# A change to a kernel

A Trainium2 kernel in Tile. Each change is traced through the code before it is run; then its result is given, and at the end why.

## The inputs

The reference program's inputs, by name, type and shape:

~~~text
L0_attn_x: float32 [4, 512, 1024]
L0_attn_w_qkv: float32 [1536, 1024]
L0_attn_b_qkv: float32 [1536]
L0_attn_w_o: float32 [1024, 1024]
L0_attn_b_o: float32 [1024]
L0_ffn_gate_w: float32 [8, 1024]
L0_ffn_base_w: float32 [1024, 1024]
L0_ffn_base_b: float32 [1024]
L0_ffn_lora_A: float32 [8, 16, 1024]
L0_ffn_lora_B: float32 [8, 1024, 16]
~~~

## The kernel

This version passes the check below. Parts that the changes do not touch are left out, as marked.

~~~python
import heapq
import math
from contextlib import ExitStack
from functools import partial
import concourse.bass as bass
import concourse.tile as tile
from concourse import mybir
from concourse.masks import make_causal_mask, make_identity
from concourse._compat import with_exitstack
F32 = mybir.dt.float32
AF = mybir.ActivationFunctionType
ALU = mybir.AluOpType
AX = mybir.AxisListType
P = 128
HEADS, KV_HEADS, HD = 32, 8, 32
GROUP = HEADS // KV_HEADS
E, R = 8, 16
LORA_SCALE = 2.0
EPS = 1e-5
MASKED = -1e30
QUADS = P // HD
SIGNAL = 0.1
FILL = 0.3
TILING = 0.4
PAIRED = 0.55
SAFE = 0.6
class Task:
    def __init__(self, at=None):
        self.at, self.then = at, []
    def finish(self, at):
        self.at = at
        then, self.then = self.then, []
        for f in then:
            f()
class Slots:
    def __init__(self, n):
        self.free, self.queue = [0.0] * n, []
    def take(self):
        task = Task()
        if self.free and not self.queue:
            task.finish(heapq.heappop(self.free))
        else:
            self.queue.append(task)
        return task
    def give(self, at):
        if self.queue:
            self.queue.pop(0).finish(at)
        else:
            heapq.heappush(self.free, at)
class Op:
    def __init__(self, urgent, **on):
        self.urgent, self.on = urgent, on
        self.ready = self.seq = self.resume = None
class Step:
    def __init__(self, us, issue, needs=(), bank=False, soon=()):
        self.us, self.issue, self.needs = us, issue, list(needs) + list(soon)
        self.tiled = False
        self.bank, self.soon = bank, soon
        self.done = Task()
class Order:
    ENGINES = ("dve", "act", "pool", "sp")
    def __init__(self, banks):
        self.now = self.at = 0.0
        self.free = dict.fromkeys(self.ENGINES, 0.0)
        self.waiting = {e: [] for e in self.ENGINES}
        self.seq = 0
        self.banks = banks
    def start(self, chain, at=0.0):
        task = Task()
        self._go_on(chain, task, at)
        return task
    def _go_on(self, chain, task, at):
        outer, self.at = self.at, at
        self._goes_on(chain, task, at)
        self.at = outer
    def _goes_on(self, chain, task, at):
# ... lines 77 to 85 left out
        elif isinstance(what, float):
            self._go_on(chain, task, at + what)
        else:
            tasks = [what] if isinstance(what, Task) else what
            left = [t for t in tasks if t.at is None]
            if not left:
# ... lines 92 to 94 left out
            def one_more():
                count[0] -= 1
                if not count[0]:
                    self._go_on(chain, task, max([at] + [t.at for t in tasks]))
# ... lines 99 to 120 left out
    def run(self, until):
        while True:
            what = self._next()
            if what is None or what[0] > until:
                return
            start, e, op = what
            for other in op.on:
                self.waiting[other].remove(op)
            us, issue = op.on[e]
            issue()
            self.free[e] = start + us
            op.resume(start + us + SIGNAL)
    def _ready(self, step):
        at = 0.0
        for t in step.needs:
            if t.at is None:
                return None
            at = max(at, t.at)
        if step.bank:
            if not self.banks.free:
                return None
            at = max(at, self.banks.free[0])
        return at
    def _take(self, step):
        if step.bank:
            heapq.heappop(self.banks.free)
        step.issue()
    def _is_ready(self, step):
        at = self._ready(step)
        return at is not None and at <= self.now
    def _comes(self, step):
        return all(t.at is not None for t in step.needs if t not in step.soon)
    def _choice(self, scores, values, lanes):
        later, ready, last = [], [], []
        score = scores[0] if scores else None
        value = values[0] if values and values[0].tiled else None
        waiting = []
        if score is not None and value is not None:
# ... lines 159 to 162 left out
        for lane in lanes:
# ... lines 164 to 167 left out
            if at <= self.now:
                if any(lane is w for w in waiting):
                    last.append(lane)
                elif at + SAFE <= self.now:
                    return lane, None
                else:
                    ready.append(lane)
        if ready or last:
# ... lines 176 to 220 left out
):
    nc = tc.nc
    NT, D = x.shape
    S = rope.shape[0]
    NQ = S // P
    ND = D // P
    NH = D // 512
    T = NT // P
    QKV = w_qkv.shape[1]
    KVD = KV_HEADS * HD
    NKT = KVD // P
    GL = E + E * R
    PSUM = bass.MemoryType.PSUM
    QSCALE = 1.0 / math.sqrt(HD)
    BANKS, SOFT, RING = 4, 8, 16
    const = ctx.enter_context(tc.tile_pool(name="const", bufs=1))
    xpool = ctx.enter_context(tc.tile_pool(name="xpool", bufs=1))
    acts = ctx.enter_context(tc.tile_pool(name="acts", bufs=2))
    ropes = ctx.enter_context(tc.tile_pool(name="ropes", bufs=1))
    qpool = ctx.enter_context(tc.tile_pool(name="qpool", bufs=8))
    kvpool = ctx.enter_context(tc.tile_pool(name="kvpool", bufs=3))
    soft = ctx.enter_context(tc.tile_pool(name="soft", bufs=SOFT))
    weights = ctx.enter_context(tc.tile_pool(name="weights", bufs=RING))
    small = ctx.enter_context(tc.tile_pool(name="small", bufs=2))
    ps_sc = ctx.enter_context(tc.tile_pool(name="ps_sc", bufs=1, space=PSUM))
    ps = ctx.enter_context(tc.tile_pool(name="ps", bufs=BANKS, space=PSUM))
    dram = ctx.enter_context(tc.tile_pool(name="dram", bufs=1, space=bass.MemoryType.DRAM))
# ... lines 248 to 253 left out
    order = Order(banks)
    start = order.start
    def dve(us, urgent, issue):
        return Op(urgent, dve=(us, issue))
    def act(us, urgent, issue):
        return Op(urgent, act=(us, issue))
    def pool(us, urgent, issue):
        return Op(urgent, pool=(us, issue))
    def sp(us, issue, urgent=0):
        return Op(urgent, sp=(us, issue))
    def copy(n, out, in_):
        return Op(
            0,
            act=(0.15 + n * 0.00085, lambda: nc.scalar.copy(out(), in_())),
            dve=(0.15 + n * 0.00105, lambda: nc.vector.tensor_copy(out(), in_())),
        )
    def combine(urgent, out, in0, in1, op, engines=("dve", "pool")):
        def issue(engine):
            engine.tensor_tensor(out=out(), in0=in0(), in1=in1(), op=op)
        on = {"dve": (0.68, partial(issue, nc.vector)), "pool": (1.3, partial(issue, nc.gpsimd))}
        return Op(urgent, **{e: on[e] for e in engines})
    ident = const.tile([P, P], F32, name="ident")
    make_identity(nc, ident)
    cmask = const.tile([P, P], F32, name="cmask")
    make_causal_mask(nc, cmask, MASKED)
    earlier = const.tile([P, E, E], F32, name="earlier")
    nc.gpsimd.memset(earlier, 1.0)
    nc.gpsimd.affine_select(
        out=earlier,
        in_=earlier,
        compare_op=ALU.is_gt,
        fill=0.0,
        base=0,
        pattern=[[1, E], [-1, E]],
        channel_multiplier=0,
    )
    neg_half = const.tile([P, 1], F32, name="neg_half")
    nc.gpsimd.memset(neg_half, -0.5)
    wkv_sb = const.tile([P, ND, 2 * KVD], F32, name="wkv_sb")
    rope_sb = const.tile([P, NQ, 2, HD], F32, name="rope_sb")
    bqkv_sb = const.tile([P, QKV], F32, name="bqkv_sb")
    bo_sb = const.tile([P, D], F32, name="bo_sb")
    wgl_sb = const.tile([P, ND, GL], F32, name="wgl_sb")
    wlora_sb = const.tile([P, D], F32, name="wlora_sb")
    bbase_sb = const.tile([P, D], F32, name="bbase_sb")
    LANDS = 2.0
    RATE = 370.0
    loaded = {}
    def load(name, kb, out, in_):
        loaded[name] = Task()
        return name, kb, out, in_
    def loads(what):
        def lands(name):
            yield LANDS
            loaded[name].finish(order.at)
        for name, kb, out, in_ in what:
            yield sp(kb / RATE, lambda: nc.sync.dma_start(out=out, in_=in_))
            start(lands(name), order.at)
    plain = {"q": w_qkv, "o": w_o, "f": w_base}
    mixed = {name: dram.tile([D, D], F32, name=f"mixed_{name}") for name in plain}
    has_mixed = {(name, c): Task() for name in plain for c in range(ND // 2)}
    biases = {
        "q": bqkv_sb,
        "o": bo_sb,
        "f": bbase_sb,
    }
    bias_steps = {name: const.tile([P, 512], F32, name=f"bias_step_{name}") for name in plain}
    has_bias = {name: Task() for name in plain}
    def mix(chunks):
        lo, hi = slice(0, 512), slice(512, D)
        for name, c in [(name, c) for name in plain for c in chunks]:
            w = plain[name]
            a_rows, b_rows = (slice((k + c) * P, (k + c + 1) * P) for k in (0, ND // 2))
            pair = []
            for rows in (a_rows, b_rows):
                yield w_slots.take()
                def bring():
                    pair.append(
                        xpool.tile([P, D], F32, tag="wide", bufs=4, name=f"mix_{name}_{c}")
                    )
                    nc.sync.dma_start(out=pair[-1], in_=w[rows, :D])
                yield sp(P * D * 4 / 1024 / RATE, bring, 1)
            yield LANDS
            a, b = pair
            for out, in0, in1 in (
                (a[:, lo], a[:, hi], a[:, lo]),
                (a[:, hi], b[:, hi], a[:, hi]),
                (b[:, hi], b[:, hi], a[:, lo]),
                (b[:, lo], b[:, lo], b[:, hi]),
            ):
                yield combine(4, lambda: out, lambda: in0, lambda: in1, ALU.subtract)
            for rows, t in ((a_rows, a), (b_rows, b)):
                yield sp(
                    P * D * 4 / 1024 / RATE,
                    lambda: nc.sync.dma_start(out=mixed[name][rows, :], in_=t),
                    1,
                )
            yield LANDS
            has_mixed[name, c].finish(order.at)
            for _ in pair:
                w_slots.give(order.at)
    def bias_step(name):
        yield loaded["b", name]
        b = biases[name]
        yield combine(
            4, lambda: bias_steps[name], lambda: b[:, 512:D], lambda: b[:, :512], ALU.subtract
        )
        has_bias[name].finish(order.at)
    class Piece:
        def __init__(self, in_, after, uses):
            self.in_, self.after, self.left, self.here = in_, after, uses, Task()
        def used(self, done):
            yield done
            self.left -= 1
            if not self.left:
                piece_slots.give(order.at)
    pieces = []
    def block(name, of, h, k, uses=1):
        new = []
        for c in range(ND // 2):
            at = (h * ND // 2 + c) * P
            after = has_mixed[name, c] if of is mixed else Task(0.0)
            new.append(Piece(of[name][at : at + P, k * 512 : (k + 1) * 512], after, uses))
        pieces.extend(new)
        return new
    def bring_pieces():
        def lands(piece):
            yield LANDS
            piece.here.finish(order.at)
        for k, piece in enumerate(pieces):
            yield piece.after
            yield piece_slots.take()
            def issue():
                piece.sb = weights.tile([P, 512], F32, tag="piece", name=f"piece_{k}")
                nc.sync.dma_start(out=piece.sb, in_=piece.in_)
            yield sp(P * 512 * 4 / 1024 / RATE, issue)
            start(lands(piece), order.at)
    class Norm:
        def __init__(self, name, urgent):
            self.name, self.urgent = name, urgent
            self.stats = None
        def half(self, src, h):
            if self.stats is None:
                self.stats = small.tile(
                    [P, NH, 6], F32, tag="stats", bufs=4, name=f"stats_{self.name}"
                )
            cols = slice(h * 512, (h + 1) * 512)
            yield dve(
                0.69,
                self.urgent,
                lambda: nc.vector.bn_stats(out=self.stats[:, h, :], in_=src()[:, cols]),
            )
        def scale(self):
            name = self.name
            def aggr():
                self.mv = small.tile([P, 2], F32, tag="mv", bufs=4, name=f"mv_{name}")
                nc.vector.bn_aggr(out=self.mv, in_=self.stats)
            def eps():
                self.veps = small.tile([P, 1], F32, tag="veps", bufs=4, name=f"veps_{name}")
                nc.vector.tensor_scalar_add(self.veps, self.mv[:, 1:2], EPS)
            def root():
                self.rstd = small.tile([P, 1], F32, tag="rstd", bufs=4, name=f"rstd_{name}")
                nc.gpsimd.tensor_tensor(out=self.rstd, in0=self.veps, in1=neg_half, op=ALU.pow)
# ... lines 417 to 419 left out
        def apply(self, dst, src, h):
            cols = slice(h * 512, (h + 1) * 512)
            yield dve(
                0.7,
                self.urgent,
                lambda: nc.vector.tensor_scalar(
# ... lines 426 to 428 left out
                    self.rstd,
                    ALU.subtract,
                    ALU.mult,
                ),
            )
    def add_half(y, z, h, urgent, either=False):
        cols = slice(h * 512, (h + 1) * 512)
        engines = ("dve", "pool") if either else ("pool",)
        yield combine(
            urgent, lambda: y()[:, cols], lambda: y()[:, cols], lambda: z()[:, cols], ALU.add, engines
        )
    def transposes(dst, src, halves, name, slot):
        steps, ready = [], []
        for h in range(NH):
            ready.append(Task())
            def issue(h=h):
                pt = ps.tile([P, 4, P], F32, tag="ps", name=f"pt_{name}_{h}")
                for c in range(4):
                    at = (4 * h + c) * P
                    nc.tensor.transpose(pt[:, c, :], src()[:, at : at + P], ident)
                def end():
                    yield step.done
                    yield copy(512, lambda: dst()[:, 4 * h : 4 * h + 4, :], lambda: pt)
                    banks.give(order.at)
                    ready[h].finish(order.at)
                step = steps_of[h]
                start(end(), order.now)
# ... lines 456 to 458 left out
    def project(lhsT, w, n, name, needs, take):
        acc = []
        steps = []
        def issue(c):
            if not acc:
                acc.append(ps.tile([P, 512], F32, tag="ps", name=f"acc_{name}"))
            last = c == len(needs) - 1
            nc.tensor.matmul(
                acc[0][:, :n], lhsT=lhsT(c), rhs=w(c), start=(c == 0), stop=last
            )
            if last:
                start(take(acc[0], steps_of[c].done), order.now)
        for c in range(len(needs)):
            us = 0.858 if n == 512 else 0.24
            steps.append(Step(us, partial(issue, c), needs[c], bank=(c == 0)))
        steps_of = list(steps)
        return steps
    def with_pieces(used, steps):
        for piece, step in zip(used, steps):
            start(piece.used(step.done))
        return steps
    def whole(name, tok_name, k, lhsT, ready, take, room, used=None, more=None):
        used = used or block(name, plain, 0, k) + block(name, plain, 1, k)
        needs = [[ready[c // 4], used[c].here] for c in range(ND)]
        needs[0] += room
        if more:
            needs.append(more[2])
        return with_pieces(
            used,
            project(
                lambda c: lhsT()[:, c, :] if c < ND else more[0](),
                lambda c: used[c].sb if c < ND else more[1],
                512,
                f"{name}_{tok_name}_{k}",
# ... lines 493 to 497 left out
    def seven(name, pair_name, tiles, ready, out, room, ended, free, more=None):
        a, b = tiles
        H = ND // 2
# ... lines 501 to 503 left out
        def part(k):
            return lambda: s[k]
        before = parts_taken[-1]
        parts_taken.append(Task())
        def parts(taken):
            yield before
            for k, in0, in1, op, wants in (
                (1, of_b[0], of_b[1], ALU.add, ready[1]),
                (2, part(1), of_a[0], ALU.subtract, ready[0][:1]),
                (3, of_a[0], of_b[0], ALU.subtract, []),
                (4, of_a[1], part(2), ALU.subtract, ready[0][1:]),
            ):
                yield wants
                yield part_slots.take()
                s[k] = acts.tile([P, H, P], F32, tag="part", bufs=4, name=f"s{k}_{name}_{pair_name}")
                yield combine(2, part(k), in0, in1, op)
                has_s[k].finish(order.at)
            taken.finish(order.at)
# ... lines 522 to 525 left out
        blocks = (
            (of_a[0], ready[0][0], plain, 0, 0),
            (part(2), has_s[2], mixed, 1, 1),
            (of_a[1], ready[0][1], plain, 1, 0),
            (part(1), has_s[1], mixed, 0, 0),
            (part(4), has_s[4], plain, 1, 1),
            (part(3), has_s[3], mixed, 0, 1),
            (of_b[1], ready[1][1], mixed, 1, 0),
# ... lines 534 to 545 left out
        def take(k, acc, when):
            in1, to, then = ends[k]
            yield when
            if k in releases:
                part_slots.give(order.at)
            if k == 2:
                free(0, order.at)
            if k == 6:
                free(1, order.at)
            if k:
                yield done[k - 1]
            if k == 0 or k == 3:
                yield has_bias[name]
            yield dve(0.69, 0, lambda: nc.vector.tensor_add(to(), acc, in1()))
            banks.give(order.at)
            if then is not None:
                into, what = then
                yield combine(1, into, into, what, ALU.add)
            done[k].finish(order.at)
            if k in finished:
                start(ended(*finished[k]), order.at)
        steps = []
        for k, (lhs, wants, of, h, half) in enumerate(blocks):
            used = block(name, of, h, half)
            needs = [[wants, piece.here] for piece in used]
            if not k:
                needs[0] += room
            extra = more[k] if more and k in more else None
            if extra:
                needs.append(extra[2])
            def lhsT(c, lhs=lhs, extra=extra):
                return lhs()[:, c, :] if c < H else extra[0]()
            def w(c, used=used, extra=extra):
                return used[c].sb if c < H else extra[1]
            steps += with_pieces(
                used,
# ... lines 582 to 584 left out
    def rotate(raw, n, i, name):
        nh, half = n // HD, HD // 2
        yield turn_slots.take()
        turn = ropes.tile([P, 512], F32, tag="turn", name=f"turn_{name}")
        raw3, turn3 = (a[:, :n].rearrange("p (h d) -> p h d", d=HD) for a in (raw, turn))
        for a, b in ((0, half), (half, 0)):
            sin = rope_sb[:, i, 1, a : a + half].unsqueeze(1).to_broadcast([P, nh, half])
            yield dve(
                0.1 + n * 0.00065,
                2,
                lambda: nc.vector.tensor_tensor(
                    out=turn3[:, :, a : a + half],
                    in0=raw3[:, :, b : b + half],
                    in1=sin,
                    op=ALU.mult,
# ... lines 600 to 613 left out
    def new_raw(name):
        return ropes.tile([P, 512], F32, tag="raw", bufs=6, name=f"raw_{name}")
    class Sequence:
        def __init__(self, b):
            self.kT = [None] * NKT
            self.kT_taken = [kT_slots.take() for _ in range(NKT)]
            self.has_k, self.v, self.has_v = {}, {}, {}
            self.b = b
            self.left = [NQ * GROUP] * NKT
            self.left_v = NQ * ND
        def k_tile(self, kt):
            if self.kT[kt] is None:
                self.kT[kt] = kvpool.tile([P, S], F32, tag="kT", name=f"kT_{self.b}_{kt}")
            return self.kT[kt]
    class Tokens:
        def __init__(self, t):
            self.t, self.i = t, t % NQ
            self.qT, self.has_q = {}, [Task() for _ in range(NH)]
            self.has_y, self.h_half = Task(), [Task() for _ in range(NH)]
            self.aT, self.has_aT = None, [Task() for _ in range(ND)]
            self.aT_taken, self.hT_taken, self.w_taken = Task(), Task(), Task()
            self.low_done = Task()
            self.q_left = [GROUP] * NH
            self.seq = None
    class Job:
        def __init__(self, tok, name, has_k=True, has_q=True):
            self.tok, self.name, self.has_k, self.has_q = tok, name, has_k, has_q
            self.issued, self.in_x = Task(), [Task() for _ in range(NH)]
            self.xn = self.tile = None
            self.left = has_k + has_q
        def xnT(self):
            if self.tile is None:
                self.tile = acts.tile([P, ND, P], F32, tag="xnT", name=f"T_xn_{self.name}")
            return self.tile
        def read(self, at):
            self.left -= 1
            if not self.left:
                xnT_slots.give(at)
    tokens = [Tokens(t) for t in range(T)]
    first = T - NQ
    line = tokens[:first] + tokens[first + 1 :] + [tokens[first]]
# ... lines 655 to 657 left out
    for n, tok in enumerate(line):
        tok.before = line[n - 1] if n else None
        tok.last = n == T - 1
    pairs = [line[n : n + 2] for n in range(0, T, 2)]
    def load_x(job):
        yield xa_slots.take()
        if job is not jobs[0]:
            yield has_wk
        rows = slice(job.tok.t * P, (job.tok.t + 1) * P)
        job.xn = xpool.tile([P, D], F32, tag="xa", bufs=1, name=f"xa_{job.name}")
        def lands(h):
            yield LANDS
            job.in_x[h].finish(order.at)
# ... lines 671 to 678 left out
    def load_y(tok):
        yield y_slots.take()
        yield has_rest
        def issue():
            tok.y = xpool.tile([P, D], F32, tag="y", bufs=2, name=f"y_{tok.t}")
            nc.sync.dma_start(out=tok.y, in_=x[tok.t * P : (tok.t + 1) * P, :])
        yield sp(P * D * 4 / 1024 / RATE, issue)
        yield LANDS
        tok.has_y.finish(order.at)
    def normed_x(job):
        norm = Norm(f"1_{job.name}", 3)
        halves = [Task() for _ in range(NH)]
        def normed():
            for h in range(NH):
                yield job.in_x[h]
                yield from norm.half(lambda: job.xn, h)
            yield from norm.scale()
            for h in range(NH):
                yield from norm.apply(lambda: job.xn, lambda: job.xn, h)
                halves[h].finish(order.at)
        start(normed())
        taken = Task()
        def take_slot():
            yield halves[0]
            yield xnT_slots.take()
            taken.finish(order.at)
        start(take_slot())
        turns, job.ready = transposes(job.xnT, lambda: job.xn, halves, f"xn_{job.name}", taken)
        def free_x():
            yield [s.done for s in turns]
            xa_slots.give(order.at)
        start(free_x())
        return turns
    def keys_values(job):
        tok, seq = job.tok, job.tok.seq
        t, i = tok.t, tok.i
        raw, has_raw, k_ready = [], Task(), Task()
        def take_raw():
            yield [job.ready[0]] + seq.kT_taken
            yield v_slots.take()
            yield raw_slots.take()
            has_raw.finish(order.at)
        start(take_raw())
        def take(acc, done):
            yield done
            job.read(order.at)
            def v_issue():
                seq.v[i] = kvpool.tile([P, KVD], F32, tag="v", bufs=6, name=f"v_{t}")
                nc.vector.tensor_add(
                    seq.v[i], acc[:, KVD : 2 * KVD], bqkv_sb[:, D + KVD : D + 2 * KVD]
                )
            yield dve(0.41, 0, v_issue)
            seq.has_v[i].finish(order.at)
            raw.append(new_raw(f"k_{t}"))
            yield dve(
                0.1 + KVD * 0.00115,
                0,
                lambda: nc.vector.tensor_add(
                    raw[0][:, :KVD], acc[:, :KVD], bqkv_sb[:, D : D + KVD]
                ),
            )
            banks.give(order.at)
            yield from rotate(raw[0], KVD, i, f"k_{t}")
            k_ready.finish(order.at)
        def turn_k():
            pt = ps.tile([P, 4, P], F32, tag="ps", name=f"pt_k_{t}")
            for kt in range(NKT):
                nc.tensor.transpose(pt[:, kt, :], raw[0][:, kt * P : (kt + 1) * P], ident)
            def end():
                yield step_k.done
                raw_slots.give(order.at)
                for kt in range(NKT):
                    yield copy(
                        P,
                        lambda: seq.k_tile(kt)[:, i * P : (i + 1) * P],
                        lambda: pt[:, kt, :],
                    )
                banks.give(order.at)
                seq.has_k[i].finish(order.at)
            start(end(), order.now)
        step_k = Step(0.23, turn_k, [k_ready], bank=True)
        needs = [[job.ready[c // 4], loaded["kv", c]] for c in range(ND)]
        needs[0] += [has_raw, loaded["b", "q"]]
        products = project(
# ... lines 763 to 765 left out
    def queries(pair, used=None):
        raw, q_ready, steps_q = {}, {}, {}
        def take_room():
            yield q_job[pair[0]].ready[0]
            for _ in range(NH * len(pair)):
                yield qT_slots.take()
                yield raw_slots.take()
            has_room.finish(order.at)
        has_room = Task()
        start(take_room())
        def out(k, h):
            if (k, h) not in raw:
                raw[k, h] = new_raw(f"q_{pair[k].t}_{h}")
            return raw[k, h]
        def ended(k, h):
            yield from rotate(raw[k, h], 512, pair[k].i, f"q_{pair[k].t}_{h}")
            q_ready[k, h].finish(order.at)
        def turn_q(k, h):
            tok = pair[k]
            pt = ps.tile([P, 4, P], F32, tag="ps", name=f"pt_q_{tok.t}_{h}")
            for c in range(4):
                nc.tensor.transpose(pt[:, c, :], raw[k, h][:, c * P : (c + 1) * P], ident)
            def end():
                yield steps_q[k, h].done
                raw_slots.give(order.at)
                tok.qT[h] = qpool.tile([P, 4, P], F32, tag="qT", name=f"qT_{tok.t}_{h}")
                yield act(
                    0.6, 0, lambda: nc.scalar.activation(tok.qT[h], pt, AF.Copy, scale=QSCALE)
                )
                banks.give(order.at)
                tok.has_q[h].finish(order.at)
            start(end(), order.now)
        for k, h in [(0, 0), (0, 1), (1, 0), (1, 1)][: NH * len(pair)]:
            q_ready[k, h] = Task()
            steps_q[k, h] = Step(0.44, partial(turn_q, k, h), [q_ready[k, h]], bank=True)
        names = [q_job[tok] for tok in pair]
        if len(pair) == 2:
            steps = seven(
                "q",
                f"{pair[0].t}",
                [job.xnT for job in names],
                [job.ready for job in names],
                out,
                [has_room],
                ended,
                lambda k, at: names[k].read(at),
            )
            return [[steps_q[0, 0], steps_q[0, 1]], [steps_q[1, 1]], [steps_q[1, 0]]], steps
        def take(h, acc, done):
            yield done
            if h == NH - 1:
                names[0].read(order.at)
            cols = slice(h * 512, (h + 1) * 512)
            yield dve(0.69, 0, lambda: nc.vector.tensor_add(out(0, h), acc, bqkv_sb[:, cols]))
            banks.give(order.at)
            yield from ended(0, h)
        steps = []
        for h in range(NH):
            steps += whole(
                "q",
                pair[0].t,
                h,
                names[0].xnT,
                names[0].ready,
                partial(take, h),
                [has_room],
                used and used[h],
            )
        return [[steps_q[0, 0], steps_q[0, 1]]], steps
    def attended(tok):
        t = tok.t
        norms = Norm(f"2_{t}", 2), Norm(f"3_{t}", 2)
        halves = [Task() for _ in range(NH)]
        summed = [Task() for _ in range(NH)]
        def take_slot():
            if tok.before is not None:
                yield tok.before.w_taken
            yield [tok.aT_taken, all_mixed]
            yield w_slots.take()
            tok.w_taken.finish(order.at)
        start(take_slot())
        def w():
            if not hasattr(tok, "w"):
                tok.w = xpool.tile([P, D], F32, tag="wide", bufs=4, name=f"w_{t}")
            return tok.w
        tok.w_tile = w
        def ended(h):
            yield from norms[0].half(w, h)
            halves[h].finish(order.at)
        def sum_half(h):
            yield from norms[0].apply(w, w, h)
            yield from add_half(lambda: tok.y, w, h, 1, tok.last)
            yield from norms[1].half(lambda: tok.y, h)
            summed[h].finish(order.at)
        def rest():
            yield halves
            yield tok.has_y
            yield from norms[0].scale()
            for h in range(NH):
                start(sum_half(h), order.at)
            yield summed
            yield from norms[1].scale()
            for h in range(NH):
                yield from norms[1].apply(w, lambda: tok.y, h)
                tok.h_half[h].finish(order.at)
        start(rest())
        return ended
    def attention_out(pair):
        ended = [attended(tok) for tok in pair]
        ready = [[tok.has_aT[ND - 1], tok.has_aT[ND - 1]] for tok in pair]
        def out(k, h):
            return pair[k].w_tile()[:, h * 512 : (h + 1) * 512]
        def free(k, at):
            aT_slots.give(at)
        tiles = [lambda tok=tok: tok.aT for tok in pair]
        if len(pair) == 2:
            return seven(
                "o",
                f"{pair[0].t}",
                tiles,
                ready,
                out,
                [pair[1].w_taken],
                lambda k, h: ended[k](h),
                free,
            )
        def take(h, acc, done):
            yield done
            if h == NH - 1:
                free(0, order.at)
            cols = slice(h * 512, (h + 1) * 512)
            yield dve(0.69, 0, lambda: nc.vector.tensor_add(out(0, h), acc, bo_sb[:, cols]))
            banks.give(order.at)
            yield from ended[0](h)
        steps = []
        for h in range(NH):
            steps += whole(
                "o", pair[0].t, h, tiles[0], ready[0], partial(take, h), [pair[0].w_taken]
            )
        return steps
    def gate(t, logits_ps, w):
        lg = small.tile([P, E], F32, tag="lg", name=f"lg_{t}")
        yield dve(0.16, 2, lambda: nc.vector.tensor_copy(lg, logits_ps))
        nmax = small.tile([P, 1], F32, tag="gmax", name=f"gmax_{t}")
        yield dve(0.16, 2, lambda: nc.vector.tensor_reduce(nmax, lg, AX.X, ALU.max, negate=True))
        own = lg.unsqueeze(2).to_broadcast([P, E, E])
        other = lg.unsqueeze(1).to_broadcast([P, E, E])
        ex = small.tile([P, E], F32, tag="ex", name=f"ex_{t}")
        def exps():
            yield act(0.3, 1, lambda: nc.scalar.activation(ex, lg, AF.Exp, bias=nmax))
        has_ex = start(exps(), order.at)
        above = small.tile([P, E, E], F32, tag="above", bufs=1, name=f"above_{t}")
        tied = small.tile([P, E, E], F32, tag="tied", bufs=1, name=f"tied_{t}")
        rank = small.tile([P, E], F32, tag="rank", name=f"rank_{t}")
        for us, issue in (
            (0.3, lambda: nc.vector.tensor_tensor(out=above, in0=other, in1=own, op=ALU.is_gt)),
            (0.3, lambda: nc.vector.tensor_tensor(out=tied, in0=other, in1=own, op=ALU.is_equal)),
            (0.3, lambda: nc.vector.tensor_tensor(out=tied, in0=tied, in1=earlier, op=ALU.mult)),
            (0.3, lambda: nc.vector.tensor_tensor(out=above, in0=above, in1=tied, op=ALU.add)),
            (0.22, lambda: nc.vector.tensor_reduce(rank, above, AX.X, ALU.add)),
        ):
            yield dve(us, 2, issue)
        yield has_ex
        total = small.tile([P, 1], F32, tag="gtot", name=f"gtot_{t}")
        yield dve(
            0.25,
            2,
            lambda: nc.vector.scalar_tensor_tensor(
                w, rank, 2.0, ex, ALU.is_lt, ALU.mult, accum_out=total
            ),
        )
        yield dve(0.16, 2, lambda: nc.vector.reciprocal(total, total))
        yield dve(
            0.23,
            2,
            lambda: nc.vector.tensor_scalar(w, w, total, LORA_SCALE, ALU.mult, ALU.mult),
        )
    def gated(tok):
        t = tok.t
        def hT():
            if not hasattr(tok, "hT"):
                tok.hT = acts.tile([P, ND, P], F32, tag="hT", name=f"T_h_{t}")
            return tok.hT
        tok.hT_tile = hT
        def take_slot():
            yield tok.h_half[0]
            if tok.before is not None:
                yield tok.before.hT_taken
            yield hT_slots.take()
            tok.hT_taken.finish(order.at)
        start(take_slot())
        turns, tok.h_ready = transposes(hT, lambda: tok.w, tok.h_half, f"h_{t}", tok.hT_taken)
        low_in = Task()
        def take_gl(gl, done):
            yield done
            w = small.tile([P, E], F32, tag="w", name=f"w_{t}")
            yield from gate(t, gl[:, :E], w)
            tok.low = small.tile([P, E, R], F32, tag="low", bufs=1, name=f"low_{t}")
            yield dve(
                0.29,
                2,
                lambda: nc.vector.tensor_tensor(
                    out=tok.low,
                    in0=gl[:, E:GL].rearrange("p (e r) -> p e r", r=R),
                    in1=w.unsqueeze(2).to_broadcast([P, E, R]),
                    op=ALU.mult,
                ),
            )
            banks.give(order.at)
            low_in.finish(order.at)
        def turn_low():
            pt = ps.tile([P, 4, P], F32, tag="ps", name=f"pt_low_{t}")
            nc.tensor.transpose(pt[:, 0, :], tok.low.rearrange("p e r -> p (e r)"), ident)
            def end():
                yield step_low.done
                tok.lowT = small.tile([P, P], F32, tag="lowT", name=f"lowT_{t}")
                yield copy(P, lambda: tok.lowT, lambda: pt[:, 0, :])
                banks.give(order.at)
                tok.low_done.finish(order.at)
            start(end(), order.now)
        step_low = Step(0.11, turn_low, [low_in], bank=True)
        gl = project(
            lambda c: hT()[:, c, :],
            lambda c: wgl_sb[:, c, :],
            GL,
            f"gl_{t}",
            [[tok.h_ready[c // 4], loaded["gl"]] for c in range(ND)],
            take_gl,
        )
        return turns, [step_low], gl
    def finished(tok):
        t = tok.t
        norm = Norm(f"4_{t}", 3)
        halves = [Task() for _ in range(NH)]
        added, out_halves = [Task() for _ in range(NH)], [Task() for _ in range(NH)]
        def ended(h):
            yield from norm.half(lambda: tok.w, h)
            halves[h].finish(order.at)
        def out_half(h):
            yield from norm.apply(lambda: tok.w, lambda: tok.w, h)
            yield from add_half(lambda: tok.y, lambda: tok.w, h, 2, tok.last)
            added[h].finish(order.at)
            cols = slice(h * 512, (h + 1) * 512)
            yield sp(
                0.7,
                lambda: nc.sync.dma_start(
                    out=out[t * P : (t + 1) * P, cols], in_=tok.y[:, cols]
                ),
            )
            yield LANDS
            out_halves[h].finish(order.at)
        def rest():
            yield halves
            yield from norm.scale()
            for h in range(NH):
                start(out_half(h), order.at)
            yield added
            w_slots.give(order.at)
            yield out_halves
            y_slots.give(order.at)
        start(rest())
        return ended
    def ffn(pair):
        ended = [finished(tok) for tok in pair]
        def to(k, h):
            return pair[k].w[:, h * 512 : (h + 1) * 512]
        def free(k, at):
            hT_slots.give(at)
        def lowT(k):
            return lambda: pair[k].lowT
        lo, hi = wlora_sb[:, :512], wlora_sb[:, 512:D]
        if len(pair) == 2:
            a, b = pair
            d, has_d = [], Task()
            def difference():
                yield [a.low_done, b.low_done]
                d.append(small.tile([P, P], F32, tag="lowTd", bufs=1, name=f"lowTd_{a.t}"))
                yield dve(0.2, 1, lambda: nc.vector.tensor_sub(d[0], a.lowT, b.lowT))
                has_d.finish(order.at)
# ... lines 1045 to 1063 left out
        tok = pair[0]
        def take(h, acc, done):
            yield done
            if h == NH - 1:
                free(0, order.at)
            cols = slice(h * 512, (h + 1) * 512)
            yield dve(0.69, 0, lambda: nc.vector.tensor_add(to(0, h), acc, bbase_sb[:, cols]))
            banks.give(order.at)
            yield from ended[0](h)
# ... lines 1073 to 1085 left out
    class Group:
        def __init__(self, tok, at, n):
            self.tok, self.seq, self.at, self.n = tok, tok.seq, at, n
            self.kt = at // GROUP
            self.name = f"{tok.t}_{at}"
            self.parts = 2 if self.tok in line[-2:] else 1
            self.exps, self.normed = [Task() for _ in range(QUADS)], [Task() for _ in range(QUADS)]
            self.pr, self.prT = [None] * QUADS, [None] * QUADS
            self.has_prT = [Task() for _ in range(QUADS)]
    def scores(g):
        tok, seq = g.tok, g.seq
        i, n = tok.i, (tok.i + 1) * P
        sc = ps_sc.tile([P, QUADS, 512], F32, tag="sc", name=f"sc_{g.name}")
# ... lines 1099 to 1109 left out
        nmax = small.tile([P, QUADS, GROUP], F32, tag="nmax", bufs=3, name=f"nmax_{g.name}")
        total = small.tile([P, QUADS, GROUP], F32, tag="total", bufs=3, name=f"total_{g.name}")
        rtot = small.tile([P, QUADS, GROUP], F32, tag="rtot", bufs=3, name=f"rtot_{g.name}")
        def quadrant(r):
            urgent = 1 + r / QUADS
            yield soft_slots.take()
            pr = soft.tile([P, GROUP, P], F32, tag="soft", name=f"pr_{g.name}_{r}")
# ... lines 1117 to 1152 left out
                kT_slots.give(order.at)
            q = QUADS // g.parts
            for r0 in range(0, QUADS, q):
                some = slice(r0, r0 + q)
                diag = sc4[:, some, :, i * P : n]
                yield dve(
                    0.15 + q * g.n * 0.135,
                    1,
                    lambda: nc.vector.tensor_tensor(
                        out=diag,
                        in0=diag,
                        in1=cmask.unsqueeze(1).unsqueeze(1).to_broadcast([P, q, g.n, P]),
                        op=ALU.add,
                    ),
                )
                yield dve(
                    0.15 + q * g.n * n * 0.00105,
                    1,
                    lambda: nc.vector.tensor_reduce(
                        nmax[:, some, : g.n], sc4[:, some], AX.X, ALU.max, negate=True
                    ),
                )
                for r in range(r0, r0 + q):
                    start(quadrant(r), order.at)
        start(softmax(), order.now)
    def turn(g, r):
        m = g.n * (g.tok.i + 1)
        pt = ps.tile([P, 4, P], F32, tag="ps", name=f"pt_p_{g.name}_{r}")
        for j in range(m):
            nc.tensor.transpose(pt[:, j, :], g.pr[r][:, j * P : (j + 1) * P], ident)
        def end():
            yield g.turned[r].done
            soft_slots.give(order.at)
            yield soft_slots.take()
            prT = g.prT[r] = soft.tile([P, NQ, P], F32, tag="soft", name=f"prT_{g.name}_{r}")
            yield copy(m * P, lambda: prT[:, :m, :], lambda: pt[:, :m, :])
            banks.give(order.at)
            g.has_prT[r].finish(order.at)
        start(end(), order.now)
    def values(g):
        tok, i = g.tok, g.tok.i
        if tok.aT is None:
            tok.aT = acts.tile([P, ND, P], F32, tag="aT", bufs=3, name=f"aT_{tok.t}")
        av = ps.tile([P, GROUP, P], F32, tag="ps", name=f"av_{g.name}")
        for c in range(g.n):
            for j in range(i + 1):
                for r in range(QUADS):
                    head = g.kt * GROUP + r
                    nc.tensor.matmul(
                        av[r * HD : (r + 1) * HD, c, :],
                        lhsT=g.seq.v[j][:, head * HD : (head + 1) * HD],
                        rhs=g.prT[r][:, c * (i + 1) + j, :],
                        start=(j == 0),
                        stop=(j == i),
                    )
        def end():
            yield g.valued.done
            for r in range(QUADS):
                soft_slots.give(order.at)
            yield copy(
                g.n * P, lambda: tok.aT[:, g.at : g.at + g.n, :], lambda: av[:, : g.n, :]
            )
            banks.give(order.at)
            for c in range(g.n):
                tok.has_aT[g.at + c].finish(order.at)
            g.seq.left_v -= g.n
            if not g.seq.left_v:
                for _ in range(NQ):
                    v_slots.give(order.at)
        start(end(), order.now)
    has_wk, has_rest, all_mixed = Task(), Task(), Task()
    def all_loads():
        wkv = [
            load(
                ("kv", c),
                P * 2 * KVD * 4 / 1024,
                wkv_sb[:, c, :],
                w_qkv[c * P : (c + 1) * P, D : D + 2 * KVD],
            )
            for c in range(ND)
        ]
        rotary = load("rope", 128, rope_sb, rope.rearrange("(i p) a d -> p i a d", p=P))
        bias_q = load(("b", "q"), 768, bqkv_sb, b_qkv.broadcast_to([P, QKV]))
        rest = [
            load(("b", "o"), 512, bo_sb, b_o.broadcast_to([P, D])),
            load("gl", 544, wgl_sb, w_gl.rearrange("(c p) e -> p c e", p=P)),
            load("lora", 512, wlora_sb, w_lora),
            load(("b", "f"), 512, bbase_sb, b_base.broadcast_to([P, D])),
        ]
        def chain():
            yield jobs[0].issued
            yield from loads(wkv)
            start(bring_pieces(), order.at)
            yield from loads([bias_q, rotary])
            has_wk.finish(order.at)
            yield jobs[1].issued
            mixes = [start(mix(range(k, ND // 2, 2)), order.at) for k in range(2)]
            yield from loads(rest)
            has_rest.finish(order.at)
            yield mixes
            all_mixed.finish(order.at)
        start(chain())
        for name in plain:
            start(bias_step(name))
    all_loads()
    sequences = [Sequence(b) for b in range(T // NQ)]
    for tok in tokens:
        tok.seq = sequences[tok.t // NQ]
        tok.seq.has_k[tok.i], tok.seq.has_v[tok.i] = Task(), Task()
    for job in jobs:
        start(load_x(job))
    for tok in line:
        start(load_y(tok))
        def take_aT(tok):
            if tok.before is not None:
                yield tok.before.aT_taken
            yield tok.has_q
            yield aT_slots.take()
            tok.aT_taken.finish(order.at)
        start(take_aT(tok))
    score_lane, value_lane, turn_lanes = [], [], []
    groups = []
    for tok in line:
        n = min(GROUP, NQ // (tok.i + 1))
        groups += [Group(tok, at, n) for at in range(0, ND, n)]
    *groups, g0, g1 = groups
    groups.append(g1)
    groups.insert(len(groups) - 2, g0)
    for k, g in enumerate(groups):
        tok = g.tok
        blocks = g.n * (tok.i + 1)
        needs = [tok.has_q[g.kt]] + [tok.seq.has_k[i] for i in range(tok.i + 1)]
        soon = groups[k - 1].exps if k else []
        if k > 1:
            needs += [s.done for s in groups[k - 2].turned]
        g.scored = Step(0.218 * blocks, partial(scores, g), needs, soon=soon)
        g.turned = [
            Step(0.109 * blocks, partial(turn, g, r), [g.normed[r]], bank=True)
            for r in range(QUADS)
        ]
        needs = [tok.seq.has_v[i] for i in range(tok.i + 1)] + [tok.aT_taken]
        g.valued = Step(0.218 * blocks, partial(values, g), needs, bank=True, soon=g.has_prT)
        g.scored.tiled = g.valued.tiled = True
        score_lane.append(g.scored)
        value_lane += g.turned + [g.valued]
    kv_lane, gl_lane, main_lane = [], [], []
    for job in jobs:
        turn_lanes.append(normed_x(job))
        if job.has_k:
            turns, products = keys_values(job)
            turn_lanes.append(turns)
            kv_lane += products
    def q_of(pair, used=None):
        turns, products = queries(pair, used)
        turn_lanes.extend(turns)
        main_lane.extend(products)
    def out_of(pair):
        main_lane.extend(attention_out(pair))
    def ffn_of(pair):
        for tok in pair:
            turns, turn_low, products = gated(tok)
            turn_lanes.extend([turns, turn_low])
            gl_lane.extend(products)
        main_lane.extend(ffn(pair))
    used = [block("q", plain, 0, k, 2) + block("q", plain, 1, k, 2) for k in range(NH)]
    for tok in pairs[0]:
        q_of([tok], used)
    q_of(pairs[1])
    for n, pair in enumerate(pairs[:-1]):
        out_of(pair)
        if n + 2 < len(pairs):
            q_of(pairs[n + 2])
        ffn_of(pair)
    for tok in pairs[-1]:
        out_of([tok])
    for tok in pairs[-1]:
        ffn_of([tok])
    order.tensor(score_lane, turn_lanes, value_lane, [gl_lane, kv_lane, main_lane])
def _arrays(inputs):
# ... lines 1332 to 1334 left out
    b, s, d = x.shape
    half = HD // 2
    paired = np.concatenate([np.arange(half) * 2, np.arange(half) * 2 + 1])
    per = P // HD
    heads = np.array(
# ... lines 1340 to 1349 left out
    order = np.concatenate([q_cols, k_cols, v_cols])
# ... lines 1351 to 1373 left out
def kernel(**inputs):
# ... lines 1375 to 1380 left out
    for name, a in laid.items():
        arrays[f"in_{name}_dram"] = a
        args.append(
            nc.dram_tensor(
# ... lines 1385 to 1387 left out
    args.append(
        nc.dram_tensor(
# ... lines 1390 to 1397 left out
~~~

## The check

Each version is built for the chip and then run in the instruction-level simulator with its race detector on. The run must end, and the outputs must be finite and agree with the reference within bounds. A version can fail by a data race, a semaphore race, a deadlock, NaN or inf, wrong values, a read of memory that it has not written, or a refusal by the build. The simulator fills memory that was never written with NaN and refuses most reads of bytes that still belong to an earlier tile. Tile gives a tile its slot at its first write; tiles of one tag take their slots in the order in which the code first writes them, while other ready work may be reordered; a deadlock over slots is found when the kernel is built. The race detector takes semaphore waits and drains, with what follows from them, as order. Queue order serves between TensorE's matmuls and transposes, except in the row-tile case below; on another engine it does not order a compute instruction's write after an earlier compute instruction's read, whatever the distance. It also counts as data races, when nothing orders them, two engines on one PSUM bank and 32-partition quadrant, reads included; two matmuls from different row tiles of one tiling mode into one bank and quadrant; and two Pool instructions in which different Q7 cores both read or both write the same 16 partitions, the cores being counted from each operand's start partition. A wait on an engine's compute instruction covers its earlier compute instructions. Most reads of SBUF or PSUM bytes last written under another tensor's name are refused, padding included.

## Change 1, to the kernel above

~~~diff
--- before.py
+++ after.py
@@ -321,7 +321,7 @@
     has_bias = {name: Task() for name in plain}
     def mix(chunks):
         lo, hi = slice(0, 512), slice(512, D)
-        for name, c in [(name, c) for name in plain for c in chunks]:
+        for name, c in chunks:
             w = plain[name]
             a_rows, b_rows = (slice((k + c) * P, (k + c + 1) * P) for k in (0, ND // 2))
             pair = []
@@ -341,7 +341,7 @@
                 (b[:, hi], b[:, hi], a[:, lo]),
                 (b[:, lo], b[:, lo], b[:, hi]),
             ):
-                yield combine(4, lambda: out, lambda: in0, lambda: in1, ALU.subtract)
+                yield combine(2, lambda: out, lambda: in0, lambda: in1, ALU.subtract)
             for rows, t in ((a_rows, a), (b_rows, b)):
                 yield sp(
                     P * D * 4 / 1024 / RATE,
@@ -840,7 +840,7 @@
         def take_slot():
             if tok.before is not None:
                 yield tok.before.w_taken
-            yield [tok.aT_taken, all_mixed]
+            yield [tok.aT_taken, has_w if tok in pairs[0] else all_mixed]
             yield w_slots.take()
             tok.w_taken.finish(order.at)
         start(take_slot())
@@ -1220,7 +1220,7 @@
                 for _ in range(NQ):
                     v_slots.give(order.at)
         start(end(), order.now)
-    has_wk, has_rest, all_mixed = Task(), Task(), Task()
+    has_wk, has_rest, has_w, all_mixed = Task(), Task(), Task(), Task()
     def all_loads():
         wkv = [
             load(
@@ -1246,10 +1246,16 @@
             yield from loads([bias_q, rotary])
             has_wk.finish(order.at)
             yield jobs[1].issued
-            mixes = [start(mix(range(k, ND // 2, 2)), order.at) for k in range(2)]
+            half = ND // 4
+            mixes = [
+                start(mix([(name, k + 2 * c) for name in ("q", "o") for c in range(half)]), order.at)
+                for k in range(2)
+            ]
             yield from loads(rest)
             has_rest.finish(order.at)
             yield mixes
+            has_w.finish(order.at)
+            yield start(mix([("f", c) for c in range(2 * half)]), order.at)
             all_mixed.finish(order.at)
         start(chain())
         for name in plain:
~~~

### Trace

1. The diff, hunk by hunk.
 - `mix`: `for name, c in chunks` takes explicit (name, chunk) pairs. It touches pool tag `wide` (4 bufs), `w_slots` and DRAM tiles `mixed_*`.
 - `mix`: the urgency of the four subtractions goes from 4 to 2; operands stay.
 - `attended.take_slot`: tokens of `pairs[0]` wait for `has_w` in place of `all_mixed`, then take a `wide` slot.
 - A new `Task`, `has_w`.
 - `chain`: two mixes over q and o, then `has_w`, then one mix over f, then `all_mixed`.

2. Are all twelve (name, chunk) pairs still made? `NH = D // 512`, and `lo, hi` cut two halves, so D = 1024, ND = 8 and `half = ND // 4` = 2. For k = 0 the list is (q,0), (q,2), (o,0), (o,2). For k = 1 it is (q,1), (q,3), (o,1), (o,3). The f list is (f,0) to (f,3). `has_mixed` has 3 × 4 = 12 keys, and 4 + 4 + 4 = 12 distinct ones are finished. First trip: c = 0 has rows 0:128 and 512:640. Last: c = 3 has rows 384:512 and 896:1024. Every row of each `mixed` tile is written once, and no two mixes write the same rows.

3. Names and Python scoping. Both arguments of `mix` are now lists of 2-tuples, so unpacking works; no `range` caller is left among the printed lines. `half` is local to the generator `chain`. The inner comprehension reads the outer `k` and is evaluated eagerly inside `start(mix([...]))`, so k is 0 and then 1. `has_w` is assigned before `all_loads()` runs and before `out_of` calls `attended`. `take_slot` reads it only at its second yield, so it is bound. `tok in pairs[0]` compares by identity, since `Tokens` defines no `__eq__`.

4. What does `yield start(mix(...), order.at)` wait for? `start` returns a `Task`. `gate` already uses that form with `has_ex = start(exps(), order.at)` followed by `yield has_ex`, and `_goes_on` wraps a single Task into a list. The line that finishes the task at the chain's end is left out, but `yield mixes` needs the same return value. So `all_mixed` finishes after (f,3).

5. Slots of `wide`: can the f mix and the tokens starve each other? The construction of `w_slots` is left out; the tag says `bufs=4`. During q and o, two mixes hold at most 2 + 2 = 4, and no token takes one, because `has_w` is not finished. At `has_w` all four have been given back by `for _ in pair: w_slots.give(order.at)`. After that the takers are the f mix (2 at a time, one chain) and the two tokens of `pairs[0]`. The third token waits on `all_mixed`.
 Worst case: both tokens hold theirs, 2 used and 2 free. The f mix takes two, writes, gives both, and repeats for c = 1, 2, 3. Middle trip c = 1: 2 + 2 = 4 again. Last trip c = 3: the same, then `all_mixed`. A half-served pair cannot be stuck, as nobody else can hold the fourth slot.

6. The circular wait to fear: the tokens' `w` is kept until `finished.rest` gives it, which needs the ffn, which needs mixed f pieces. The f pieces wait on `has_mixed["f", c]`, and step 5 shows the f mix advancing on two slots while the tokens keep theirs. `bring_pieces` may stand at `yield piece.after`, but it does so before `piece_slots.take()`, so it holds no piece slot for the waiting piece. The mix takes no piece slots at all. No cycle there.

7. Does the built Tile program share that freedom? The real tiles are first written in code order: possibly mix f0 a, b, then w_A, w_B, then f1 a, b, f2 a, b. If slots turned strictly in rotation, f2's tiles could demand the slots of w_A and w_B, whose release needs mixed f: a deadlock. The allocator, however, takes a slot from a free pool, not a rotation. Any tile whose accessors are done frees its own slot, so f2 reuses f1's. In code order at most four are live at every first write, since each `give` comes after the issue of a tile's last readers, in `mix` the store DMAs `out=mixed[name][rows, :]`. Every wait then points backwards in code order, and the order is acyclic.

8. Can a token's `w` be written before its slot is taken? For `pairs[0]`, `attention_out` passes room `[pair[1].w_taken]`, and the second token's `take_slot` first yields `tok.before.w_taken`, so both are taken before the first o step (`if not k: needs[0] += room`). The first write is `tensor_add(to(), acc, in1())` through `out(k, h)`, after that step. It creates the tile under its own name; `bn_stats` of each half follows the full write of that half.

9. Do the o products of `pairs[0]` read mixed o too early? They use `block(name, of, ...)` with `after = has_mixed[name, c]` per piece. That task finishes after both store DMAs were issued plus `LANDS`, so the piece load stands after the store in code order and Tile adds the DRAM read-after-write wait. It never rested on `all_mixed`. The f pieces get the same from their own keys. The queue does not order the piece load after the store; the completion semaphore that Tile emits orders them.

10. Late binding in `mix`: `lambda: out` and `bring` read generator locals. Each `yield` of an Op resumes only after `issue()` has run (`op.resume` follows `issue()`), so `a`, `b`, `rows`, `t` and `name` still have their values. The two chains are separate generators with separate locals.

11. Order and legality of the subtractions. The first overwrites `a[:, lo]` with a_hi − a_lo. The second makes `a[:, hi]` = b_hi − a_hi. The third makes `b[:, hi]` = b_hi − (a_hi − a_lo). The last makes `b[:, lo]` = b_lo − that. The sequence is untouched and serial through yields. SBUF fp32 operands on VectorE or Pool stay legal. Urgency 2 changes only the choice in `_next`, which is left out; it reorders issues, and Tile derives the waits from the resulting code order. Between Pool instructions each core stays on its own partitions, as all operands start at partition 0.

12. Deadlock in the planner's lane order: `main_lane` runs q(0), q(1), q(pair 1), o(pair 0), q(pair 2) if present, f(pair 0). Pair 0's room now comes earlier, and later pairs' room still follows `all_mixed`, which needs no main-lane step. Part slots, raw slots and banks have no new holder. The choice lines in `_choice` and `tensor` are left out; nothing printed makes the new timing starve a lane.

13. Weighing. No printed line loses a write, a chunk or a wait. The riskiest new access is the mixing of f through `wide` while two tokens' `w` tiles are live. It is closed by `has_w if tok in pairs[0] else all_mixed` together with `bufs=4` and the single f chain (2 + 2 = 4). The remaining doubt is a slot deadlock in the real allocator or an effect of the changed schedule in the unseen lines. The forecast is a pass.

Verdict before the run: it passes the check (chance of passing: 86 in 100).

### Result

The version deadlocked.

~~~text
DeadlockException: Deadlock detected!
Tile above_1_2339 (needed by I-2344, InstTensorTensor from kernel.py::921) is waiting for a slot of tag 'above' of pool 'small' (bufs=1); all of that tag's slots are held by above_0_2298.
If the tiles on a line above must be live at the same time, raise bufs= for their tag or give some of them another tag.
  line 1399, in kernel: with _tile.TileContext(nc) as tc:
~~~

## Trying a fix

The message says that `above_1`, first written by I-2344, waits for the one slot of tag `above`, held by `above_0` (2298). `gate` writes `above`, later adds `tied` into it and reduces it into `rank`, with a `yield` between. No planner slot guards `above` or `tied`, so token 1's gate can be issued before token 0's reduce, which then stands behind I-2344 on VectorE. Likely `has_w if tok in pairs[0]` lets both gates meet the f mix, whose `combine(2, ...)` now ties with their urgency 2. The repair must hold two gates' tiles. A third cannot join: `out_of` of the next pair follows `ffn_of` on `main_lane`, which needs both `low_done`. `low` has the same slip until `turn_low`. Restoring urgency 4 would only move the timing.

~~~diff
--- before.py
+++ after.py
@@ -915,6 +915,6 @@
             yield act(0.3, 1, lambda: nc.scalar.activation(ex, lg, AF.Exp, bias=nmax))
         has_ex = start(exps(), order.at)
-        above = small.tile([P, E, E], F32, tag="above", bufs=1, name=f"above_{t}")
-        tied = small.tile([P, E, E], F32, tag="tied", bufs=1, name=f"tied_{t}")
+        above = small.tile([P, E, E], F32, tag="above", bufs=2, name=f"above_{t}")
+        tied = small.tile([P, E, E], F32, tag="tied", bufs=2, name=f"tied_{t}")
         rank = small.tile([P, E], F32, tag="rank", name=f"rank_{t}")
         for us, issue in (
@@ -961,5 +961,5 @@
             w = small.tile([P, E], F32, tag="w", name=f"w_{t}")
             yield from gate(t, gl[:, :E], w)
-            tok.low = small.tile([P, E, R], F32, tag="low", bufs=1, name=f"low_{t}")
+            tok.low = small.tile([P, E, R], F32, tag="low", bufs=2, name=f"low_{t}")
             yield dve(
                 0.29,
~~~

Both tokens of a pair now have their own `above`, `tied` and `low`, as `lg`, `ex`, `rank` and `w` already do, so either gate may be issued between the other's steps. The planner's order stays as it was. The patch adds 256 + 256 + 512 = 1024 bytes per partition; the printed tiles sum to roughly 205 KiB of about 208 KiB, so space is tight. A second slot fault hidden behind this one is the other risk; a pass remains likelier. Chance of passing: 80 in 100.

The patched version passed the check.

The run confirms that a second slot for `above`, `tied` and `low` cures the fault for the check; the patched version was not run on a chip. It keeps the whole change and gives up 1024 bytes per partition. No run tested the `tied` or the `low` lines alone; the message names only `above`. That the f mix brought the two gates together is inferred from the code, not shown by a run. "A third cannot join" rests partly on left-out `ffn` lines, and "would only move the timing" was not run. `lowTd`, with `bufs=1` per pair, leans on the same unseen order.

## Why change 1 failed

The deciding rule is the check's own: a tile gets its slot at its first write, and tiles of one tag are first written in code order. With one slot, the last use of a tile must therefore not stand behind the next tile's first write, in its engine's order or through what it waits for; here the uses of both tiles are all on VectorE. No printed line ensured that for two gates. Before the change, timing alone kept them apart, as far as the printed lines show.

On a chip. The build stops while the instructions are being ordered, so no program exists and nothing reaches a chip.

The trace in hindsight. Step 4 cited `gate` only for its `has_ex` form; no step looked at the tiles it makes. Step 11 dismissed the urgency hunk: "it reorders issues, and Tile derives the waits from the resulting code order". Semaphore waits follow that order, but where the engine must issue in that order, the lives of a single-slot tag's tiles whose uses are all on one engine, as here on VectorE, must not interleave in it, so reordering was itself the danger. Step 12 found no new holder after naming only part slots, raw slots and banks. Step 7 concluded "Every wait then points backwards in code order" from tag `wide` alone. Step 13 named the mixing of f through `wide` as the riskiest new access; the tag that failed was `above`.

Printed code showed the gap. `above`, `tied` and `low` carry `bufs=1`, no printed `take()` counts their tags, and `gated` sets up one such chain per token. No printed line makes token 1's `take_gl` wait for token 0's gate. In the kernel before the change every token's `w` waited for `all_mixed`, so mixing was over before any gate began. The exact overlap could not be computed, but the exposure could be found, and 86 was too high.

To carry over. When a change to urgencies or start conditions lets work of several tokens overlap in a planned issue order, list every tag in the chains that can now interleave that has fewer slots than tiles that may be live at once. For each, find the line that keeps the next tile's first write behind the last use of the tile that must free its slot; modelled timing alone is not such a line.
